# A change to a kernel

A Trainium2 kernel in raw Bass. Each change is traced through the code before it is run; then its result is given, and at the end why.

## The inputs

From the reference program:

~~~python
kernel_name = 'mk_prb_d1_jaxref_r8_455eb1'
~~~

The reference program's inputs, by name, type and shape:

~~~text
L0_attn_hidden_states: float32 [1, 1024, 512]
L0_attn_in_proj_w: float32 [18560, 512]
L0_attn_conv_w: float32 [10240, 1, 4]
L0_attn_conv_b: float32 [10240]
L0_attn_dt_bias: float32 [128]
L0_attn_A_log: float32 [128]
L0_attn_D: float32 [128]
L0_attn_norm_w: float32 [8192]
L0_attn_out_proj_w: float32 [512, 8192]
L0_ffn_c1_w: float32 [16, 512]
L0_ffn_c2_w: float32 [1792, 16]
L0_ffn_w1: float32 [1792, 512]
L0_ffn_w2t: float32 [1792, 512]
~~~

## The kernel

This version passes the check below. Parts that the changes do not touch are left out, as marked.

~~~python
from contextlib import ExitStack
import concourse.bass as bass
from concourse import mybir
F32 = mybir.dt.float32
BF16 = mybir.dt.bfloat16
F32R = mybir.dt.float32r
ALU = mybir.AluOpType
ACT = mybir.ActivationFunctionType
AX = mybir.AxisListType
P = 128
L = 1024
HID = 512
KT = HID // P
NH = 128
HD = 64
DIN = NH * HD
G = 8
N = 128
CW = 4
HG = NH // G
GC = HG * HD
XT = GC // P
WT = XT + 2
HALVES = 2
TH = L // HALVES
CH = TH // P
NT = L // P
EPS = 1e-5
INTER = 1792
BLK = 32
RANK = 16
FT = INTER // P
NBT = P // BLK
STEPS = 2 * FT
CUM = 8
PERM = 16
OUTW = 12
TABS = 3
CREDIT = 8
CB = 4
PARTS = 3
PAIRS = P // 2
SEG = PAIRS + PARTS * HG
ROWS = SEG + PARTS
FAR = -1.0e30
UNITS = HALVES * G
CELLS = UNITS * CH
PIECES = 4
AHEAD = 3
ORDER = [("x", 2), ("x", 3), ("z", 0), ("x", 4),
# ... lines 51 to 53 left out
TILES = len(ORDER)
PLACES = [[0, 1, 2, 3], [4, 5, 6, 7, 8], [9, 10, 11, 12], [13, 14, 15, 16, 17]]
def bc(ap, axis, shape):
    return ap.unsqueeze(axis).broadcast_to(shape)
def build(nc, hidden, wp, wdt, cw, cb, dt_bias, a_log, d_skip, norm_w, wout, c1, c2, w1, w2, out):
    sets = ExitStack()
    with sets:
        def sb(ctx, name, shape, dt=F32):
            return ctx.enter_context(nc.sbuf_tensor(name, shape, dt))
        def pb(ctx, name, shape, dt=F32):
            return ctx.enter_context(nc.psum_tensor(name, shape, dt))
        def sem(name):
            return sets.enter_context(nc.semaphore(name))
        cs_dram = nc.dram_tensor("cs_scratch", [PARTS, NH, L], BF16, kind="Internal").ap()
        ecs_dram = nc.dram_tensor("ecs_scratch", [NT, G, 2, XT, P], F32, kind="Internal").ap()
        tab_dram = nc.dram_tensor("tab_scratch", [HALVES, G, P, TABS * CH * HG], F32, kind="Internal").ap()
        state_dram = nc.dram_tensor("state_scratch", [G, P, GC], F32, kind="Internal").ap()
        xn_dram = nc.dram_tensor("xn_scratch", [P, 2, KT, TH], F32, kind="Internal").ap()
        whi_dram = nc.dram_tensor("whi_scratch", [G, P, XT, HID], F32, kind="Internal").ap()
        wlo_dram = nc.dram_tensor("wlo_scratch", [G, P, XT, HID], F32, kind="Internal").ap()
        rest_dram = nc.dram_tensor("rest_scratch", [P, CH * HID], F32, kind="Internal").ap()
# ... lines 75 to 105 left out
        def _(sp):
            first[0](sp)
            second[0](sp)
        @block.tensor
        def _(pe):
            first[1](pe)
            second[1](pe)
        @block.scalar
        def _(act):
            first[2](act)
            second[2](act)
        @block.gpsimd
        def _(pool):
            first[3](pool)
            second[3](pool)
        @block.vector
        def _(dve):
            first[4](dve)
            second[4](dve)
def prologue(nc, sb, sem, banks, xnp, acc, ident, upper, epsc, hidden, wdt, dt_bias, a_log, c1, c2, w1, w2,
# ... lines 126 to 128 left out
    with ExitStack() as ctx:
# ... lines 130 to 200 left out
        def split(half):
            return xnq if half else xnp
        def residual(t):
            return acc[:, t, :] if t < CH else rest[:, t - CH, :]
        def normed(t):
            return (xnz if t < CH else xn1)[:, :, (t % CH) * P:(t % CH + 1) * P]
        def total(t):
            return banks[1 + t % CH // 2][:, (t % 2) * HID:(t % 2 + 1) * HID]
        def item1(n):
            return 2 * n - 1 if n else 0
        def item2(n):
            return 2 * n + 2 if n < STEPS - 1 else 2 * n + 1
        def source(i):
            if i == 0:
                return w1[0]
            n = STEPS - 1 if i == 2 * STEPS - 1 else (i + 1) // 2 if i % 2 else i // 2 - 1
            return w1[n % FT] if i % 2 and i < 2 * STEPS - 1 else w2[n % FT]
        def flipped(t):
            if t < CH:
                return banks[t % 2][:, 0:HID]
            return banks[1][:, (t + 1) % 2 * HID:((t + 1) % 2 + 1) * HID]
        def halfbank(n):
            return inner[:, (n % 2) * TH:(n % 2 + 1) * TH]
        def sync(sp):
# ... lines 225 to 242 left out
            for i in range(AHEAD, 2 * STEPS):
# ... lines 244 to 250 left out
                n = i // 2 - OUTW - 2
                if 0 <= n < XT and i % 2 == 0:
                    sp.wait_ge(st_lo, n + 1)
                    sp.dma_start(whi_dram[0][:, n], stagh[:].bitcast(F32)).then_inc(d_st, 16)
                    sp.dma_start(wlo_dram[0][:, n], stage[:]).then_inc(d_st, 16)
                if 0 <= n < XT - 1 and i % 2 == 1:
                    sp.wait_ge(d_st, 32 * (n + 1))
                    sp.dma_start(stage[:], wout[0][:, n + 1]).then_inc(d_raw, 16)
# ... lines 259 to 266 left out
        def gpsimd(pool):
            def low(i):
                pool.wait_ge(s_hi, i + 1)
                pool.tensor_tensor(wxp[:, i % 2, 1], wxs[:, i % AHEAD], wxp[:, i % 2, 0], ALU.subtract).then_inc(s_lo, 1)
            def low_tile(k):
                pool.wait_ge(w_hi, CREDIT + k + 1)
                pool.tensor_tensor(wxp[:, k % 2, 1], wxs[:, k % AHEAD], wxp[:, k % 2, 0], ALU.subtract).then_inc(w_lo, 1)
            def low_hidden(n):
                pool.wait_ge(s_hh, n + 1)
                if n >= 2:
                    pool.wait_ge(s_o, n - 1)
                pool.tensor_tensor(hmp[:, n % 2, 1], hm[:, n % 2], hmp[:, n % 2, 0], ALU.subtract).then_inc(s_hl, 1)
            pool.sem_inc(w_lo, CREDIT)
            pool.memset(ident[:], 0.0).then_inc(s_pool, 1)
            pool.memset(upper[:], 1.0).then_inc(s_pool, 1)
# ... lines 282 to 351 left out
        def scalar(act):
            def high(i):
                act.wait_ge(d_f[i % AHEAD], 16 * (i // AHEAD + 1))
                if i == 2:
                    act.wait_ge(s_in, 1)
                elif i > 2 and i % 2:
                    act.wait_ge(s_in, (i - 1) // 2 + 1)
                elif i > 2:
                    act.wait_ge(s_o, (i - 2) // 2)
                act.activation(wxp[:, i % 2, 0], wxs[:, i % AHEAD], ACT.Copy).then_inc(s_hi, 1)
            def high_tile(k):
                act.wait_ge(d_w[k], 16)
                act.wait_ge(s_o, STEPS - 1 + k)
                act.activation(wxp[:, k % 2, 0], wxs[:, k % AHEAD], ACT.Copy).then_inc(w_hi, 1)
            def copy_mask(n):
                act.wait_ge(s_mt, n + 1)
                if n >= 2:
                    act.wait_ge(s_hm, n - 1)
                act.activation(maskT[:, n % 2], turned, ACT.Copy).then_inc(s_mc, 1)
            def high_hidden(n):
                act.wait_ge(s_hm, n + 1)
                if n >= 2:
                    act.wait_ge(s_o, n - 1)
                act.activation(hmp[:, n % 2, 0], hm[:, n % 2], ACT.Copy).then_inc(s_hh, 1)
            act.sem_inc(w_hi, CREDIT)
            def spread(half):
                part = slice(half * CH, (half + 1) * CH)
                act.wait_ge(s_bn, 2 * CH * (half + 1))
                act.activation(rstd[:, part], mv[:, part, 1], ACT.Sqrt, bias=epsc[:, 0:1]).then_inc(s_std, 1)
            def turned_x(t):
                act.wait_ge(s_xt, t + 1)
                act.activation(normed(t), flipped(t).rearrange("p (k c) -> p k c", k=KT), ACT.Copy).then_inc(s_xnT, 1)
            def part_x(half):
                act.wait_ge(s_xnT, CH * (half + 1))
                act.activation(split(half)[:, 0], (xn1 if half else xnz)[:], ACT.Copy).then_inc(s_part, 1)
            def ranks(half):
                act.wait_ge(s_r, half + 1)
                act.activation(tT[:, half * TH:(half + 1) * TH], banks[3][0:RANK, half * TH:(half + 1) * TH],
                               ACT.Copy).then_inc(s_rc, 1)
# ... lines 391 to 460 left out
        def vector(dve):
# ... lines 462 to 479 left out
            def hidden_units(n):
                dve.wait_ge(s_mc, n + 1)
                dve.wait_ge(s_in, n + 1)
                if n >= 2:
                    dve.wait_ge(s_hh, n - 1)
                    dve.wait_ge(s_hl, n - 1)
                dve.scalar_tensor_tensor(out=hm[:, n % 2], in0=halfbank(n), scalar=0.0, in1=maskT[:, n % 2],
                                         op0=ALU.max, op1=ALU.mult).then_inc(s_hm, 1)
            def add_up(half):
                for t in range(half * CH, (half + 1) * CH):
                    dve.wait_ge(s_o, (half + 1) * FT)
                    dve.wait_ge(s_xn, NT)
                    dve.tensor_tensor(residual(t), total(t), residual(t), ALU.add).then_inc(s_add, 1)
# ... lines 493 to 543 left out
            def measure(t):
                dve.wait_ge(s_hid[t], 16)
                dve.bn_stats(stats[:, t, :], residual(t)).then_inc(s_bn, 1)
                dve.wait_ge(s_bn, 2 * t + 1)
                dve.bn_aggr(mv[:, t, :], stats[:, t, :]).then_inc(s_bn, 1)
            def invert(half):
                part = slice(half * CH, (half + 1) * CH)
                dve.wait_ge(s_std, half + 1)
                dve.reciprocal(rstd[:, part], rstd[:, part]).then_inc(s_rstd, 1)
                dve.wait_ge(s_rstd, half + 1)
            def normalize(t):
                if t >= 2:
                    dve.wait_ge(s_xt, t - 1)
                dve.tensor_scalar(xn[:, t % 2, :], residual(t), mv[:, t, 0:1], rstd[:, t:t + 1],
                                  ALU.subtract, ALU.mult).then_inc(s_xn, 1)
            def add_bias(half):
                dve.wait_ge(s_dtm, half + 1)
                dve.tensor_tensor(v[:, half * CH:(half + 1) * CH, :],
                                  banks[2][:, half * 512:(half + 1) * 512].rearrange("p (t h) -> p t h", t=CH),
                                  bc(dtb[:], 1, [P, CH, NH]), ALU.add).then_inc(s_v, 1)
# ... lines 564 to 598 left out
            dve.wait_ge(s_add, NT)
            dve.sem_inc(left, 1)
        def tensor(pe):
            def gate(n):
                half, f = n // FT, n % FT
                if n:
                    pe.wait_ge(s_m, 4 * n - 2)
                for c in range(CH):
                    t = half * CH + c
                    last = pe.matmul(gates[:, c * P:(c + 1) * P], tT[:, t * P:(t + 1) * P], c2s[:, f * P:(f + 1) * P],
                                     start=True, stop=True)
                last.then_inc(s_gate, 1)
            def inward(n):
                half, i = n // FT, item1(n)
                pe.wait_ge(s_lo, i + 1)
                if n % FT == 0:
                    pe.wait_ge(s_split, half + 1)
                if n >= 2:
                    pe.wait_ge(s_hm, n - 1)
                for kk in range(KT):
                    for a, b in ((0, 0), (0, 1), (1, 0)):
                        last = pe.matmul(halfbank(n), wxp[:, i % 2, a, kk, :], split(half)[:, b, kk, :],
                                         start=kk == 0 and a + b == 0, stop=kk == KT - 1 and a == 1)
                last.then_inc(s_in, 1)
            def turn(n):
                pe.wait_ge(s_pick, n + 1)
                if n:
                    pe.wait_ge(s_mc, n)
                if CUM <= n - 2 < CUM + NT:
                    pe.wait_ge(s_cs, 3 * (n - 2 - CUM) + 2)
                if PERM <= n - 2 < PERM + NT:
                    pe.wait_ge(s_trc, n - 1 - PERM)
                for c in range(CH):
                    last = pe.transpose(turned[:, c * P:(c + 1) * P], mask[:, n % 2, c, :], identb[:])
                last.then_inc(s_mt, 1)
            def outward(n):
                half, f, i = n // FT, n % FT, item2(n)
                pe.wait_ge(s_lo, i + 1)
                pe.wait_ge(s_hl, n + 1)
                if n == FT:
                    pe.wait_ge(s_add, CH)
                flat = [wxp[:, i % 2, b].rearrange("p k c -> p (k c)") for b in range(2)]
                for c in range(CH):
                    for a, b in ((0, 0), (0, 1), (1, 0)):
                        last = pe.matmul(total(half * CH + c), hmp[:, n % 2, a, c * P:(c + 1) * P], flat[b],
                                         start=f == 0 and a + b == 0, stop=f == FT - 1 and a == 1)
                last.then_inc(s_o, 1)
            def cumulate(n):
                t = n - CUM
                pe.wait_ge(s_mc, n + 2)
                if t:
                    pe.wait_ge(s_cs, 3 * t)
                pe.wait_ge(s_sp, 3)
                for a in range(2):
                    last = pe.matmul(spare[:, a * P:(a + 1) * P], upper[:, a, :], v[:, t, :], start=True, stop=True)
                last.then_inc(s_csm, 1)
            def turn_sums(n):
# ... lines 656 to 666 left out
                last.then_inc(s_tr, 1)
            pe.sem_inc(t_mm, CREDIT)
            pe.wait_ge(s_const, 4)
            def flip(t):
                pe.wait_ge(s_xn, t + 1)
                if t >= 2:
                    pe.wait_ge(s_xnT, t - 1)
                for k in range(KT):
                    last = pe.transpose(flipped(t)[:, k * P:(k + 1) * P], xn[:, t % 2, k * P:(k + 1) * P], ident[:])
                last.then_inc(s_xt, 1)
            def to_rank(half):
                pe.wait_ge(s_xnT, CH * (half + 1))
                for k in range(KT):
                    last = pe.matmul(banks[3][0:RANK, half * TH:(half + 1) * TH], c1s[:, k, :],
                                     (xn1 if half else xnz)[:, k, :], start=k == 0, stop=k == KT - 1)
                last.then_inc(s_r, 1)
            def steps_of(half):
                for c in range(CH):
                    t = half * CH + c
                    for k in range(KT):
                        last = pe.matmul(banks[2][:, t * P:(t + 1) * P], normed(t)[:, k, :], wdts[:, k, :],
                                         start=k == 0, stop=k == KT - 1)
                last.then_inc(s_dtm, 1)
# ... lines 690 to 714 left out
                    turn(n + 1)
                if n == 0:
                    pe.wait_ge(s_v, 2)
                outward(n)
                if CUM <= n < CUM + NT:
                    cumulate(n)
                if PERM <= n < PERM + NT:
                    turn_sums(n)
            for k in range(2):
                pe.wait_ge(w_lo, CREDIT + k + 1)
                pe.wait_ge(s_hm, STEPS - 1 + k)
                for kk in range(KT):
                    for a, b in ((0, 0), (0, 1), (1, 0)):
                        last = pe.matmul(halfbank(k), wxp[:, k % 2, a, kk, :], xnp[:, b, kk, :],
                                         start=kk == 0 and a + b == 0, stop=kk == KT - 1 and a == 1)
                last.then_inc(t_mm, 1)
        return sync, tensor, scalar, gpsimd, vector
def scan(nc, sb, sem, banks, wxs, wxp, segl, segr, d_w, xnp, acc, ident, upper, epsc, wp, cws, cbs, nws,
         dch, d_const, d_saved, d_rest, left, w_hi, w_lo, t_mm, shared, cs_dram, ecs_dram, tab_dram, rest_dram,
         state_dram, out):
    stage, stagh, wout, whi_dram, wlo_dram, xn_dram, d_raw, st_sc, st_hi, st_lo, d_st = shared
    with ExitStack() as ctx:
        xT = [sb(ctx, f"xT{p}", [P, WT, TH]) for p in range(2)]
        gT = [sb(ctx, f"gT{p}", [P, XT, TH]) for p in range(2)]
        wosh = sb(ctx, "wosh", [P, XT, HID], F32R)
        wosl = sb(ctx, "wosl", [P, XT, HID], F32R)
        conv = sb(ctx, "conv", [P, CB, TH])
        halo = sb(ctx, "halo", [P, G, WT, CW - 1])
        before = sb(ctx, "before", [P, WT, CW - 1])
        tab = sb(ctx, "tab", [P, 2, TABS, CH, HG])
        M = sb(ctx, "M", [P, HG, P])
        S = sb(ctx, "S", [P, GC])
        xdt = sb(ctx, "xdt", [P, 2, GC])
        xdec = sb(ctx, "xdec", [P, GC])
        ecs = sb(ctx, "ecs", [P, XT, P])
        yh = sb(ctx, "yh", [P, XT, P], F32R)
        yl = sb(ctx, "yl", [P, XT, P], F32R)
        ya = sb(ctx, "ya", [P, XT, P])
        ys = sb(ctx, "ys", [P, P])
        gb = sb(ctx, "gb", [P, 2, P])
        one = sb(ctx, "one", [P, 1])
        nhalf = sb(ctx, "nhalf", [P, 1])
        var = sb(ctx, "var", [P, 2])
        rn = sb(ctx, "rn", [P, 2])
        d_cs, d_state_in, d_spill = (sem(x) for x in ("d_cs", "d_state_in", "d_spill"))
        d_wh = [sem(f"d_wh{n}") for n in range(PIECES)]
        d_wl = [sem(f"d_wl{n}") for n in range(PIECES)]
        d_xn = [sem(f"d_xn{n}") for n in range(KT)]
        xn_free = sem("xn_free")
        d_out, d_acc_in = sem("d_out"), sem("d_acc_in")
        d_ecs = sem("d_ecs")
        d_tab = [sem(f"d_tab{p}") for p in range(2)]
        built = sem("built")
        tap_d, conv_step, conv_d, silu_d, z_d = (
            sem(x) for x in ("tap_d", "conv_step", "conv_d", "silu_d", "z_d"))
        yo_mm, st_mm, xt_mm, yd_mm, sa_mm, sb_mm, g_mm, o_mm, q_mm = (
            sem(x) for x in ("yo_mm", "st_mm", "xt_mm", "yd_mm", "sa_mm", "sb_mm", "g_mm", "o_mm", "q_mm"))
        e_a, e_b, y_sq, y_hi, y_lo = (sem(x) for x in ("e_a", "e_b", "y_sq", "y_hi", "y_lo"))
        s_mul, s_add, u1_d, u2_d, u3_d, y_d, x_dt, x_dec, g_cp, m_mul, y_s, r_v, acc_d = (
            sem(x) for x in ("s_mul", "s_add", "u1_d", "u2_d", "u3_d", "y_d", "x_dt", "x_dec", "g_cp", "m_mul",
                             "y_s", "r_v", "acc_d"))
        y_rn, skip_d = sem("y_rn"), sem("skip_d")
        halo_step, halo_d = sem("halo_step"), sem("halo_d")
        tb, X, Y, Z = banks
        CONVS = [sum(kind == "x" for kind, _ in ORDER[:n]) for n in range(TILES + 1)]
        def done(n):
            return n + CREDIT
        def place(q):
            u = q // CH
            return u, u // G, u % G, q % CH
        def tiles_of(q):
            u, _, _, c = place(q)
            if u + 1 == UNITS:
                return []
            return [(u + 1) * TILES + n for n in PLACES[c]]
        def tile(k):
            u = k // TILES
            kind, j = ORDER[k % TILES]
            return u, u // G, u % G, kind, j
        def convs(k):
            return k // TILES * WT + CONVS[k % TILES]
        def gates(k):
            return k - convs(k)
        def fresh(q):
            _, half, _, c = place(q)
            return half == 0 and c == 0
        def spreads(q):
            return sum(not fresh(p) for p in range(q + 1))
        def squares(q):
            return xdt[:, q % 2].rearrange("p (t i) -> p t i", t=XT)
        def slices(q):
            u, half, g, c = place(q)
            if half or g + 1 == G:
                return []
            return [(g + 1) * XT + 2 * c + r for r in range(2)]
        def closes(q):
            return G * TILES - 1 in tiles_of(q)
        def dead(q):
            _, half, _, c = place(q)
            return half == HALVES - 1 and c == CH - 1
        def tokens(q):
            c = q % CH
            return slice(c * P, (c + 1) * P)
        def bank(k):
            return tb[:, (k % 2) * TH:(k % 2 + 1) * TH]
        def into(q):
            if q // CH + 1 < UNITS:
                return Y[:, 512:512 + HID]
            return tb[:, q % 2 * TH:q % 2 * TH + HID]
        def sync(sp):
            def load_tile(k):
                if k < UNITS * TILES:
                    u, _, g, _, _ = tile(k)
                    sp.wait_ge(w_lo, done(k - AHEAD + 1))
                    sp.dma_start(wxs[:, k % AHEAD], wp[g, k % TILES]).then_inc(d_w[k % AHEAD], 16)
            def load_tab(u):
                half, g = u // G, u % G
                sp.wait_ge(s_add, done((u - 1) * CH))
                sp.dma_start(tab[:, u % 2].rearrange("p a c h -> p (a c h)"), tab_dram[half, g]
                             ).then_inc(d_tab[u % 2], 16)
                for m in range(PARTS):
                    sp.dma_start(segl[PAIRS + m * HG:PAIRS + (m + 1) * HG, u % 2],
                                 cs_dram[m, g * HG:(g + 1) * HG, half * TH:(half + 1) * TH].rearrange(
                                     "h (c t) -> h c t", c=CH)).then_inc(d_tab[u % 2], 16)
            def spill(u):
                sp.wait_ge(s_add, done((u + 1) * CH))
                sp.dma_start(state_dram[u % G], S[:]).then_inc(d_spill, 16)
            def load_state(u):
                q = u * CH
                sp.wait_ge(yo_mm, done(q))
                sp.wait_ge(s_add, done(q))
                sp.wait_ge(d_spill, 16 * G)
                sp.dma_start(S[:], state_dram[u % G]).then_inc(d_state_in, 16)
            def fetch(n):
                sp.wait_ge(d_st, 32 * n)
                sp.dma_start(stage[:], wout[n // XT][:, n % XT]).then_inc(d_raw, 16)
            def keep(n):
                sp.wait_ge(st_lo, n + 1)
                sp.dma_start(whi_dram[n // XT][:, n % XT], stagh[:].bitcast(F32)).then_inc(d_st, 16)
                sp.dma_start(wlo_dram[n // XT][:, n % XT], stage[:]).then_inc(d_st, 16)
            def other_half():
                for kk in range(KT // 2):
                    sp.wait_ge(xn_free, kk + 1)
                    sp.dma_start(xnp[:, :, kk].bitcast(F32), xn_dram[:, :, kk]).then_inc(d_xn[kk], 16)
            def leave(q):
                _, half, _, c = place(q)
                t = half * CH + c
                sp.wait_ge(acc_d, done(q + 1))
                sp.dma_start(out[t * P:(t + 1) * P, :], acc[:, c, :]).then_inc(d_out, 16)
            def renew(q):
                c = q % CH
                sp.wait_ge(d_rest, 16)
                sp.wait_ge(d_out, 16 * (c + 1))
                sp.dma_start(acc[:, c, :], rest_dram[:, c * HID:(c + 1) * HID]).then_inc(d_acc_in, 16)
            load_tile(AHEAD + 1)
            sp.wait_ge(left, 1)
            sp.wait_ge(d_saved, 16 * (3 + HALVES))
            load_tab(0)
            for k in range(AHEAD + 2, TILES + AHEAD + 2):
                load_tile(k)
            for q in range(CELLS):
                u, half, g, c = place(q)
                if c == 1 and u + 1 < UNITS:
                    load_tab(u + 1)
                if c == CH - 1 and half == 0:
                    spill(u)
                if c == CH - 1 and u + 1 < UNITS and u + 1 >= G:
                    load_state(u + 1)
                if q >= 2 and (q - 2) // CH == G - 1:
                    renew(q - 2)
                two = slices(q)
                if q == 0:
                    fetch(two[0])
                for i, k in enumerate(tiles_of(q)):
                    if i == 3 and closes(q):
                        other_half()
                    load_tile(k + 2 + AHEAD)
                    if two and i == 1:
                        keep(two[0])
                        fetch(two[1])
                    if two and i == 3:
                        keep(two[1])
                        if slices(q + 1):
                            fetch(slices(q + 1)[0])
                if q and (q - 1) // CH % G == G - 1:
                    leave(q - 1)
            leave(CELLS - 1)
            sp.wait_ge(d_out, 16 * NT)
            sp.wait_ge(d_spill, 16 * G)
        def tensor(pe):
            for s in (yo_mm, st_mm, xt_mm, yd_mm, sa_mm, sb_mm, g_mm, o_mm, q_mm):
                pe.sem_inc(s, CREDIT)
            def project(k):
                pe.wait_ge(w_lo, done(k + 1))
# ... lines 909 to 913 left out
                for kk in range(KT):
                    if k == G * TILES:
                        pe.wait_ge(d_xn[kk], 16)
                    for a, b in ((0, 0), (0, 1), (1, 0)):
                        last = pe.matmul(bank(k), wxp[:, k % 2, a, kk, :], xnp[:, b, kk, :],
                                         start=kk == 0 and a + b == 0, stop=kk == KT - 1 and a == 1)
                    if k == G * TILES - 1 and kk < KT - 1:
                        last.then_inc(xn_free, 1)
                last.then_inc(t_mm, 1)
            def from_state(q):
                u, half, g, c = place(q)
                if fresh(q):
                    pe.sem_inc(yo_mm, 1)
                    return
                if c == 0:
# ... lines 929 to 932 left out
                pe.wait_ge(x_dt, done(q + 1))
                pe.wait_ge(x_dec, done(q + 1))
                for t in range(XT):
                    last = pe.matmul(Z[:, t * P:(t + 1) * P], S[:, t * P:(t + 1) * P], xT[u % 2][:, 1, tokens(q)],
                                     start=True, stop=True)
                last.then_inc(yo_mm, 1)
            def into_state(q):
                if dead(q):
                    pe.sem_inc(st_mm, 1)
                    return
                pe.wait_ge(x_dec, done(q + 1))
                pe.wait_ge(g_cp, done(q + 1))
                pe.wait_ge(e_b, done(q + 1))
                for b in range(2):
                    last = pe.matmul(X[:, b * 512:(b + 1) * 512], gb[:, 1, :], xdec[:, b * 512:(b + 1) * 512],
                                     start=True, stop=True)
                last.then_inc(st_mm, 1)
            def turn_x(q):
                u, _, _, c = place(q)
                pe.wait_ge(u1_d, done(q))
                pe.wait_ge(x_dec, done(q))
                if c == 0:
                    pe.wait_ge(silu_d, done(u * WT + XT))
                for t in range(XT):
                    last = pe.transpose(Z[:, t * P:(t + 1) * P], xT[u % 2][:, 2 + t, tokens(q)], ident[:])
                last.then_inc(xt_mm, 1)
            def diagonal(q):
                pe.wait_ge(m_mul, done(q + 1))
                pe.wait_ge(x_dt, done(q + 1))
                if q // CH + 1 < UNITS or q % CH == 0:
                    pe.wait_ge(acc_d, done(q))
                else:
                    pe.wait_ge(r_v, done(q))
                for h in range(HG):
                    part = slice(h % 2 * HD, (h % 2 + 1) * HD)
                    last = pe.matmul(Y[part, h // 2 * P:(h // 2 + 1) * P], xdt[:, q % 2, h * HD:(h + 1) * HD], M[:, h, :],
                                     start=True, stop=True)
                last.then_inc(yd_mm, 1)
            def segment(q, n):
                for b in range(2):
                    head = n * (HG // 2) + b * (HG // 4)
                    last = pe.matmul(X[:, b * 512:(b + 1) * 512], segl[:, q // CH % 2, q % CH],
                                     segr[:, head:head + HG // 4, :].rearrange("p h t -> p (h t)"),
                                     start=True, stop=True)
                last.then_inc(sb_mm if n else sa_mm, 1)
            def segment_a(q):
                u, _, _, c = place(q)
                if c == 0:
                    pe.wait_ge(d_tab[u % 2], (u // 2 + 1) * 16 * (1 + PARTS))
                pe.wait_ge(d_cs, 16 * (q + 1))
                pe.wait_ge(s_add, done(q))
                pe.wait_ge(e_b, done(q))
                segment(q, 0)
            def segment_b(q):
                pe.wait_ge(e_a, done(q + 1))
                segment(q, 1)
            def gram(q):
                u, _, _, c = place(q)
                pe.wait_ge(u3_d, done(q))
                if c == 0:
                    pe.wait_ge(silu_d, done((u + 1) * WT))
                pe.matmul(Y[:, 0:P], xT[u % 2][:, 0, tokens(q)], xT[u % 2][:, 1, tokens(q)], start=True, stop=True)
                pe.transpose(Y[:, P:2 * P], xT[u % 2][:, 0, tokens(q)], ident[:]).then_inc(g_mm, 1)
            def project_out(q):
                u, _, _, c = place(q)
                y_out = into(q)
                def low_weights():
                    for t in range(XT):
                        pe.wait_ge(d_wl[t * PIECES // XT], 16 * (u + 1))
                        last = pe.matmul(y_out, yh[:, t, :], wosl[:, t, :], start=False, stop=c == 0 and t == XT - 1)
                    return last
                if q // CH + 1 == UNITS:
                    if q % CH == 0:
                        pe.wait_ge(conv_d, done(convs(UNITS * TILES)))
                        pe.wait_ge(z_d, done(gates(UNITS * TILES)))
                    pe.wait_ge(acc_d, done(q - 1))
                for t in range(XT):
                    if q + 1 == CELLS:
                        pe.wait_ge(y_hi, done(q + 1 + t // (XT // 2)))
                    else:
                        pe.wait_ge(y_hi, done(q + 1))
                    pe.wait_ge(d_wh[t * PIECES // XT], 16 * (u + 1))
                    pe.matmul(y_out, yh[:, t, :], wosh[:, t, :], start=t == 0, stop=False)
                if q + 1 == CELLS:
                    square_sum(q)
                if c:
                    low_weights()
                pe.wait_ge(y_lo, done(q + 1 if q + 1 < CELLS else q + 2))
                for t in range(XT):
                    last = pe.matmul(y_out, yl[:, t, :], wosh[:, t, :],
                                     start=False, stop=c > 0 and t == XT - 1)
                if c == 0:
                    last = low_weights()
                last.then_inc(o_mm, 1)
            def square_sum(q):
                pe.wait_ge(y_s, done(q + 1))
                pe.matmul(Y[:, 2 * P:2 * P + 1], ys[:], one[:], start=True, stop=True).then_inc(q_mm, 1)
            for k in range(TILES):
                if k == 8:
                    segment_a(0)
                if k == 13:
                    segment_b(0)
                if k == 14:
                    turn_x(0)
                if k >= 2:
                    project(k)
            pe.wait_ge(built, 2)
            gram(0)
            from_state(0)
            into_state(0)
            turn_x(1)
            for q in range(CELLS):
                ks = tiles_of(q)
                more = q + 1 < CELLS
                for k in ks[0:2]:
                    project(k)
                diagonal(q)
                if more:
                    segment_a(q + 1)
                for k in ks[2:3]:
                    project(k)
                if more:
                    from_state(q + 1)
                for k in ks[3:4]:
                    project(k)
                if closes(q):
                    for k in ks[4:]:
                        project(k)
                if more:
                    segment_b(q + 1)
                    gram(q + 1)
                project_out(q)
                if more:
                    square_sum(q)
                if not closes(q):
                    for k in ks[4:]:
                        project(k)
                if more:
                    into_state(q + 1)
                if q + 2 < CELLS:
                    turn_x(q + 2)
        def scalar(act):
            for s in (tap_d, silu_d, z_d, e_a, e_b, y_sq, y_hi, skip_d):
                act.sem_inc(s, CREDIT)
            act.wait_ge(d_const, 16 * 5)
            def load_row(q):
                if q < CELLS:
                    _, half, g, c = place(q)
                    t0 = (half * CH + c) * P
                    act.wait_ge(sb_mm, done(q))
                    act.dma_start(segr[SEG:], cs_dram[:, g * HG:(g + 1) * HG, t0:t0 + P]).then_inc(d_cs, 16)
            def load_ecs(q):
                if q < CELLS and not fresh(q):
                    _, half, g, c = place(q)
                    act.wait_ge(u2_d, done(q))
                    for e in range(2):
                        act.dma_start(ecs[e * HD:(e + 1) * HD].rearrange("p t i -> p (t i)"),
                                      bc(ecs_dram[half * CH + c, g, e].rearrange("t i -> (t i)"), 0, [HD, XT * P])
                                      ).then_inc(d_ecs, 16)
            def load_high(u):
                act.wait_ge(o_mm, done(u * CH))
                act.wait_ge(d_st, 32 * XT * min(u + 1, G))
                for n in range(PIECES):
                    part = slice(n * XT // PIECES, (n + 1) * XT // PIECES)
                    act.dma_start(wosh[:, part].bitcast(F32), whi_dram[u % G][:, part]).then_inc(d_wh[n], 16)
            def load_low(u):
                for n in range(PIECES):
                    part = slice(n * XT // PIECES, (n + 1) * XT // PIECES)
                    act.dma_start(wosl[:, part].bitcast(F32), wlo_dram[u % G][:, part]).then_inc(d_wl[n], 16)
            def other_half():
                for kk in range(KT // 2, KT):
                    if kk < KT - 1:
                        act.wait_ge(xn_free, kk + 1)
                    else:
                        act.wait_ge(t_mm, done(G * TILES))
                    act.dma_start(xnp[:, :, kk].bitcast(F32), xn_dram[:, :, kk]).then_inc(d_xn[kk], 16)
            def refine(n):
                act.wait_ge(d_raw, 16 * (n + 1))
                act.activation(stage[:], stage[:], ACT.Copy, scale=nws[:, n // XT, n % XT:n % XT + 1]).then_inc(st_sc, 1)
                act.wait_ge(st_sc, n + 1)
                act.activation(stagh[:], stage[:], ACT.Copy).then_inc(st_hi, 1)
            def high(k):
                if k < UNITS * TILES:
                    act.wait_ge(d_w[k % AHEAD], 16 * (k // AHEAD + 1))
                    act.wait_ge(t_mm, done(k - 1))
                    act.activation(wxp[:, k % 2, 0], wxs[:, k % AHEAD], ACT.Copy).then_inc(w_hi, 1)
            def tap(k):
                _, _, g, _, j = tile(k)
                n = convs(k)
                act.wait_ge(t_mm, done(k + 1))
                act.wait_ge(silu_d, done(n + 1 - CB))
                act.activation(conv[:, n % CB], bank(k), ACT.Identity, scale=cws[:, g, j, CW - 1:CW],
                               bias=cbs[:, g, j:j + 1]).then_inc(tap_d, 1)
            def gate(k):
                u, _, _, _, j = tile(k)
                act.wait_ge(t_mm, done(k + 1))
                if j == 0:
                    act.wait_ge(o_mm, done((u - 1) * CH))
                act.activation(gT[u % 2][:, j, :], bank(k), ACT.Silu).then_inc(z_d, 1)
            def leave_bank(k):
                if tile(k)[3] == "x":
                    tap(k)
                else:
                    gate(k)
                high(k + 2)
            def silu(k):
                u, _, _, kind, j = tile(k)
                if kind == "x":
                    n = convs(k)
                    act.wait_ge(conv_d, done(n + 1))
                    if n == WT:
                        act.wait_ge(d_rest, 16)
                    if n % WT == 0:
                        act.wait_ge(y_d, done((u - 1) * CH))
                    act.activation(xT[u % 2][:, j, :], conv[:, n % CB], ACT.Silu).then_inc(silu_d, 1)
            def exp_a(q):
                act.wait_ge(sa_mm, done(q + 1))
                act.wait_ge(yd_mm, done(q))
                act.activation(M[:, 0:HG // 2].rearrange("p h t -> p (h t)"), X[:], ACT.Exp).then_inc(e_a, 1)
            def exp_b(q):
                act.wait_ge(sb_mm, done(q + 1))
                act.activation(M[:, HG // 2:].rearrange("p h t -> p (h t)"), X[:], ACT.Exp).then_inc(e_b, 1)
            def skip(q):
                u, _, g, c = place(q)
                act.wait_ge(y_d, done(q))
                if c == 0:
                    act.wait_ge(silu_d, done(u * WT + XT))
                for t in range(XT):
                    last = act.activation(ya[:, t, :], xT[u % 2][:, 2 + t, tokens(q)], ACT.Copy, scale=dch[:, g, t:t + 1])
                last.then_inc(skip_d, 1)
            def square(q):
                u, _, _, _ = place(q)
                act.wait_ge(y_d, done(q + 1 if q + 1 < CELLS else q + 2))
                act.wait_ge(y_s, done(q))
                act.activation(squares(q), gT[u % 2][:, :, tokens(q)], ACT.Square).then_inc(y_sq, 1)
            def high_y(q):
                u, _, _, _ = place(q)
                act.wait_ge(o_mm, done(q))
                if q + 1 < CELLS:
                    act.wait_ge(y_d, done(q + 1))
                    act.activation(yh[:], gT[u % 2][:, :, tokens(q)], ACT.Copy).then_inc(y_hi, 1)
                else:
                    for n in range(2):
                        part = slice(n * XT // 2, (n + 1) * XT // 2)
                        act.wait_ge(y_d, done(q + 1 + n))
                        act.activation(yh[:, part], gT[u % 2][:, part, tokens(q)], ACT.Copy).then_inc(y_hi, 1)
# ... lines 1179 to 1196 left out
            load_ecs(1)
            for q in range(CELLS):
                ks = tiles_of(q)
                more = q + 1 < CELLS
                two = slices(q)
                fill = q % CH == 0 and q > 0
                for k in tiles_of(q - 1)[3:] if q else []:
                    silu(k)
                if fill:
                    load_high(q // CH)
                for k in ks[0:1]:
                    leave_bank(k)
                if q and more:
                    load_ecs(q + 1)
                if fill:
# ... lines 1212 to 1247 left out
        def gpsimd(pool):
            pool.wait_ge(d_const, 16 * 5)
            for s in (u2_d, y_lo, y_rn, halo_step, halo_d):
                pool.sem_inc(s, CREDIT)
            def low(k):
                if k < UNITS * TILES:
                    pool.wait_ge(w_hi, done(k + 1))
                    pool.tensor_tensor(wxp[:, k % 2, 1], wxs[:, k % AHEAD], wxp[:, k % 2, 0],
                                       ALU.subtract).then_inc(w_lo, 1)
            def combine(g):
                pool.wait_ge(conv_d, done((g + 1) * WT))
                pool.tensor_tensor(before[:, :, 0:2], halo[:, g, :, 1:], bc(cws[:, g, :, 1], 2, [P, WT, 2]),
                                   ALU.mult).then_inc(halo_step, 1)
                pool.tensor_tensor(before[:, :, 2], halo[:, g, :, 2], cws[:, g, :, 2], ALU.mult).then_inc(halo_step, 1)
                pool.wait_ge(halo_step, done(4 * g + 2))
                pool.tensor_tensor(halo[:, g], halo[:, g], bc(cws[:, g, :, 0], 2, [P, WT, CW - 1]),
                                   ALU.mult).then_inc(halo_step, 1)
                pool.wait_ge(halo_step, done(4 * g + 3))
                pool.tensor_tensor(halo[:, g, :, 0:2], halo[:, g, :, 0:2], before[:, :, 0:2], ALU.add).then_inc(halo_step, 1)
                pool.wait_ge(halo_step, done(4 * g + 4))
                pool.tensor_tensor(halo[:, g, :, 0], halo[:, g, :, 0], before[:, :, 2], ALU.add).then_inc(halo_d, 1)
            def join(q):
                pool.wait_ge(u1_d, done(q + 1))
                pool.wait_ge(skip_d, done(q + 1))
                if fresh(q):
                    pool.sem_inc(u2_d, 1)
                else:
                    pool.tensor_tensor(ya[:], ya[:], ecs[:], ALU.add).then_inc(u2_d, 1)
            def low_y(q):
                u, _, _, _ = place(q)
                pool.wait_ge(o_mm, done(q))
                if q + 1 < CELLS:
                    pool.wait_ge(y_hi, done(q + 1))
                    pool.tensor_tensor(yl[:], gT[u % 2][:, :, tokens(q)], yh[:], ALU.subtract).then_inc(y_lo, 1)
# ... lines 1282 to 1287 left out
            def rest_of(n):
                pool.wait_ge(st_hi, n + 1)
                pool.tensor_tensor(stage[:].bitcast(F32R), stage[:], stagh[:], ALU.subtract).then_inc(st_lo, 1)
            def rnorm(q):
                pool.wait_ge(r_v, done(q + 1))
                pool.wait_ge(acc_d, done(q - 1))
                pool.tensor_tensor(rn[:, q % 2:q % 2 + 1], var[:, q % 2:q % 2 + 1], nhalf[:], ALU.pow).then_inc(y_rn, 1)
            pool.wait_ge(left, 1)
            pool.memset(one[:], 1.0).then_inc(built, 1)
            pool.memset(nhalf[:], -0.5).then_inc(built, 1)
            for k in range(TILES):
                low(k + 2)
            join(0)
            for q in range(CELLS):
                two = slices(q)
                for k in tiles_of(q)[:2]:
# ... lines 1304 to 1309 left out
                for k in tiles_of(q)[3 if closes(q) else 2:4]:
                    low(k + 2)
                if q + 2 == CELLS:
                    join(q + 1)
                rnorm(q)
                if two:
                    rest_of(two[1])
                if q + 2 < CELLS:
                    join(q + 1)
                u, half, g, c = place(q)
                if c == 0 and half == 0:
                    combine(g)
                for k in tiles_of(q)[4:]:
                    low(k + 2)
        def vector(dve):
            for s in (conv_step, conv_d, s_mul, s_add, u1_d, u3_d, y_d, x_dt, x_dec, g_cp, m_mul, y_s, r_v, acc_d):
                dve.sem_inc(s, CREDIT)
            dve.wait_ge(d_const, 16 * 5)
            def convolve(k):
                u, half, g, kind, j = tile(k)
                if kind == "z":
                    return
                n = convs(k)
                dve.wait_ge(tap_d, done(n + 1))
                if half == 0:
                    dve.tensor_copy(halo[:, g, j, :], bank(k)[:, TH - (CW - 1):])
                else:
                    dve.wait_ge(halo_d, done(g + 1))
                    dve.tensor_tensor(conv[:, n % CB, 0:CW - 1], conv[:, n % CB, 0:CW - 1], halo[:, g, j, :], ALU.add)
                for i in range(CW - 1):
                    back = CW - 1 - i
                    if i:
                        dve.wait_ge(conv_step, done(2 * n + i))
                    last = dve.scalar_tensor_tensor(out=conv[:, n % CB, back:], in0=bank(k)[:, 0:TH - back],
                                                    scalar=cws[:, g, j, i:i + 1], in1=conv[:, n % CB, back:],
                                                    op0=ALU.mult, op1=ALU.add)
                    last.then_inc(conv_step if i < CW - 2 else conv_d, 1)
            def heads(ap):
                return ap.rearrange("p (h d) -> p h d", h=HG)
            def scale_state(q):
                u, half, g, c = place(q)
                if fresh(q) or dead(q):
                    return
                if c == 0:
                    dve.wait_ge(d_state_in, 16 * (g + 1))
                else:
                    dve.wait_ge(s_add, done(q))
                dve.wait_ge(yo_mm, done(q + 1))
                dve.tensor_tensor(heads(S), heads(S), bc(tab[:, u % 2, 2, c], 2, [P, HG, HD]), ALU.mult).then_inc(s_mul, 1)
            def add_state(q):
                _, _, g, _ = place(q)
                if dead(q):
                    dve.sem_inc(s_mul, 1)
                    dve.sem_inc(s_add, 1)
                    return
                dve.wait_ge(st_mm, done(q + 1))
                if fresh(q):
                    dve.wait_ge(yo_mm, done(q))
                    if g:
                        dve.wait_ge(d_spill, 16 * g)
                    dve.sem_inc(s_mul, 1)
                    dve.tensor_copy(S[:], X[:]).then_inc(s_add, 1)
                else:
                    dve.wait_ge(s_mul, done(q + 1))
                    dve.tensor_tensor(S[:], X[:], S[:], ALU.add).then_inc(s_add, 1)
            def decay_off(q):
                if fresh(q):
                    dve.sem_inc(u1_d, 1)
                    return
                dve.wait_ge(yo_mm, done(q + 1))
                dve.wait_ge(d_ecs, 32 * spreads(q))
                past = ecs[:].rearrange("p t i -> p (t i)")
                dve.tensor_tensor(past, Z[:], past, ALU.mult).then_inc(u1_d, 1)
            def add_diagonal(q):
                dve.wait_ge(yd_mm, done(q + 1))
                dve.wait_ge(u2_d, done(q + 1))
                if q + 1 < CELLS:
                    dve.tensor_tensor(ya[:].rearrange("p t i -> p (t i)"), Y[:], ya[:].rearrange("p t i -> p (t i)"),
                                      ALU.add).then_inc(u3_d, 1)
                    return
                for n in range(2):
                    part = slice(n * XT // 2, (n + 1) * XT // 2)
                    dve.tensor_tensor(ya[:, part].rearrange("p t i -> p (t i)"), Y[:, n * 512:(n + 1) * 512],
                                      ya[:, part].rearrange("p t i -> p (t i)"), ALU.add).then_inc(u3_d, 1)
                    gate_part(q, n)
            def gate_part(q, n):
                u, _, _, _ = place(q)
                part = slice(n * XT // 2, (n + 1) * XT // 2)
                dve.wait_ge(u3_d, done(q + 1 + n))
                g = gT[u % 2][:, part, tokens(q)]
                dve.tensor_tensor(g, ya[:, part], g, ALU.mult).then_inc(y_d, 1)
            def gate(q):
                u, _, _, c = place(q)
                if q + 1 == CELLS:
                    return
                if c == 0:
                    dve.wait_ge(z_d, done((u + 1) * XT))
                dve.wait_ge(u3_d, done(q + 1))
                g = gT[u % 2][:, :, tokens(q)]
                dve.tensor_tensor(g, ya[:], g, ALU.mult).then_inc(y_d, 1)
            def scale_x(q):
                u, _, _, c = place(q)
                if c == 0:
                    dve.wait_ge(d_tab[u % 2], (u // 2 + 1) * 16 * (1 + PARTS))
                dve.wait_ge(xt_mm, done(q + 1))
                dve.wait_ge(yd_mm, done(q - 1))
                dve.tensor_tensor(heads(xdt[:, q % 2]), heads(Z[:]), bc(tab[:, u % 2, 0, c], 2, [P, HG, HD]),
                                  ALU.mult).then_inc(x_dt, 1)
                dve.wait_ge(st_mm, done(q))
                dve.tensor_tensor(heads(xdec[:]), heads(Z[:]), bc(tab[:, u % 2, 1, c], 2, [P, HG, HD]),
                                  ALU.mult).then_inc(x_dec, 1)
            def take_gram(q):
                dve.wait_ge(g_mm, done(q + 1))
                dve.wait_ge(st_mm, done(q))
                dve.wait_ge(m_mul, done(q))
                dve.tensor_tensor(gb[:].rearrange("p a c -> p (a c)"), Y[:, 0:2 * P],
                                  upper[:].rearrange("p a c -> p (a c)"), ALU.mult).then_inc(g_cp, 1)
            def weigh(q, n):
                dve.wait_ge(e_b if n else e_a, done(q + 1))
                dve.wait_ge(g_cp, done(q + 1))
                hs = slice(n * (HG // 2), (n + 1) * (HG // 2))
                last = dve.scalar_tensor_tensor(out=M[:, hs], in0=M[:, hs], scalar=1.0,
                                                in1=bc(gb[:, 0, :], 1, [P, HG // 2, P]), op0=ALU.min, op1=ALU.mult)
                if n:
                    last.then_inc(m_mul, 1)
            def sum_tiles(q):
                dve.wait_ge(y_sq, done(q + 1))
                dve.wait_ge(q_mm, done(q))
                dve.tensor_reduce(ys[:], squares(q).rearrange("p t i -> p i t"), AX.X, ALU.add).then_inc(y_s, 1)
            def variance(q):
                dve.wait_ge(q_mm, done(q + 1))
                dve.tensor_scalar(var[:, q % 2:q % 2 + 1], Y[:, 2 * P:2 * P + 1], 1.0 / GC, EPS,
                                  ALU.mult, ALU.add).then_inc(r_v, 1)
            def add_out(q):
                _, half, g, c = place(q)
                if half == 1 and g == 0:
                    dve.wait_ge(d_acc_in, 16 * (c + 1))
                dve.wait_ge(o_mm, done(q + 1))
                dve.wait_ge(y_rn, done(q + 1))
                dve.scalar_tensor_tensor(out=acc[:, c, :], in0=into(q), scalar=rn[:, q % 2:q % 2 + 1],
                                         in1=acc[:, c, :], op0=ALU.mult, op1=ALU.add).then_inc(acc_d, 1)
            for k in range(TILES):
                convolve(k)
                if k == 14:
                    scale_x(0)
            take_gram(0)
            weigh(0, 0)
            weigh(0, 1)
            decay_off(0)
            add_state(0)
            scale_x(1)
            for q in range(CELLS):
                ks = tiles_of(q)
                more = q + 1 < CELLS
                for k in ks[0:2]:
                    convolve(k)
                add_diagonal(q)
                gate(q)
                for k in ks[2:3]:
                    convolve(k)
                if more:
                    decay_off(q + 1)
                    scale_state(q + 1)
                    take_gram(q + 1)
                    weigh(q + 1, 0)
                sum_tiles(q)
                for k in ks[3:4]:
                    convolve(k)
                if more:
                    weigh(q + 1, 1)
                variance(q)
                for k in ks[4:]:
                    convolve(k)
                if more:
                    add_state(q + 1)
                if q + 2 < CELLS:
                    scale_x(q + 2)
                add_out(q)
        return sync, tensor, scalar, gpsimd, vector
def kernel(**inputs):
    import numpy as np
    import concourse.bacc as bacc
    from concourse.bass_utils import run_bass_kernel_spmd
    def arr(name):
        return np.asarray(inputs["L0_" + name])
    w = arr("attn_in_proj_w")
    conv_dim = DIN + 2 * G * N
    def by_group(a):
        rest = a.shape[1:]
        x = a[:DIN].reshape(G, XT, P, *rest)
        b = a[DIN:DIN + G * N].reshape(G, 1, P, *rest)
        c = a[DIN + G * N:DIN + 2 * G * N].reshape(G, 1, P, *rest)
        return np.concatenate([b, c, x], axis=1)
    wx = by_group(w[DIN:DIN + conv_dim])
    wz = w[:DIN].reshape(G, XT, P, HID)
    wp = np.stack([(wx if kind == "x" else wz)[:, j] for kind, j in ORDER], axis=1)
    arrays = {
        "hidden": arr("attn_hidden_states").reshape(L, HID),
        "wp": wp.reshape(G, TILES, P, KT, P).transpose(0, 1, 4, 3, 2),
        "wdt": w[DIN + conv_dim:].reshape(NH, KT, P).transpose(2, 1, 0),
        "cw": by_group(arr("attn_conv_w").reshape(conv_dim, CW)).transpose(2, 0, 1, 3).reshape(P, G, WT * CW),
        "cb": by_group(arr("attn_conv_b")).transpose(2, 0, 1),
        "dt_bias": arr("attn_dt_bias"),
        "a_log": arr("attn_A_log"),
        "d_skip": arr("attn_D").reshape(G, XT, 2).transpose(2, 0, 1),
        "norm_w": arr("attn_norm_w").reshape(G, XT, P).transpose(2, 0, 1),
        "wout": arr("attn_out_proj_w").reshape(HID, G, XT, P).transpose(1, 3, 2, 0),
        "c1": arr("ffn_c1_w").reshape(RANK, KT, P).transpose(2, 1, 0),
        "c2": arr("ffn_c2_w").transpose(1, 0),
        "w1": arr("ffn_w1").reshape(FT, P, KT, P).transpose(0, 3, 2, 1),
        "w2": arr("ffn_w2t").reshape(FT, P, KT, P),
    }
    arrays = {k: np.ascontiguousarray(v) for k, v in arrays.items()}
    nc = bacc.Bacc("TRN2", target_bir_lowering=False, num_devices=1)
    args = [nc.dram_tensor(k, v.shape, mybir.dt.from_np(v.dtype), kind="ExternalInput").ap() for k, v in arrays.items()]
    out = nc.dram_tensor("out", (L, HID), F32, kind="ExternalOutput").ap()
    build(nc, *args, out)
    r = run_bass_kernel_spmd(nc, [arrays], core_ids=[0])
    return r.results[0]["out"].reshape(1, L, HID)
~~~

## The check

Each version is built for the chip and then run in the instruction-level simulator with its race detector on. The run must end, and the outputs must be finite and agree with the reference within bounds. A version can fail by a data race, a semaphore race, a deadlock, NaN or inf, wrong values, a read of memory that it has not written, or a refusal by the build. The simulator fills memory that was never written with NaN and refuses most reads of bytes that still belong to an earlier tile.

## Change 1, to the kernel above

~~~diff
--- before.py
+++ after.py
@@ -807,6 +807,8 @@
             if half or g + 1 == G:
                 return []
             return [(g + 1) * XT + 2 * c + r for r in range(2)]
+        def last_unit(q):
+            return q // CH + 1 == UNITS
         def closes(q):
             return G * TILES - 1 in tiles_of(q)
         def dead(q):
@@ -1025,6 +1027,14 @@
                     last = low_weights()
                 last.then_inc(o_mm, 1)
             def square_sum(q):
+                if last_unit(q):
+                    pe.wait_ge(y_sq, done(q + 1))
+                    if q + 1 < CELLS:
+                        pe.wait_ge(g_cp, done(q + 2))
+                    for t in range(XT):
+                        last = pe.matmul(Y[:, 2 * P:2 * P + 1], squares(q)[:, t, :], one[:], start=t == 0, stop=t == XT - 1)
+                    last.then_inc(q_mm, 1)
+                    return
                 pe.wait_ge(y_s, done(q + 1))
                 pe.matmul(Y[:, 2 * P:2 * P + 1], ys[:], one[:], start=True, stop=True).then_inc(q_mm, 1)
             for k in range(TILES):
@@ -1413,6 +1423,8 @@
                     dve.wait_ge(d_tab[u % 2], (u // 2 + 1) * 16 * (1 + PARTS))
                 dve.wait_ge(xt_mm, done(q + 1))
                 dve.wait_ge(yd_mm, done(q - 1))
+                if q >= 2 and last_unit(q - 2):
+                    dve.wait_ge(q_mm, done(q - 1))
                 dve.tensor_tensor(heads(xdt[:, q % 2]), heads(Z[:]), bc(tab[:, u % 2, 0, c], 2, [P, HG, HD]),
                                   ALU.mult).then_inc(x_dt, 1)
                 dve.wait_ge(st_mm, done(q))
@@ -1433,6 +1445,9 @@
                 if n:
                     last.then_inc(m_mul, 1)
             def sum_tiles(q):
+                if last_unit(q):
+                    dve.sem_inc(y_s, 1)
+                    return
                 dve.wait_ge(y_sq, done(q + 1))
                 dve.wait_ge(q_mm, done(q))
                 dve.tensor_reduce(ys[:], squares(q).rearrange("p t i -> p i t"), AX.X, ALU.add).then_inc(y_s, 1)
~~~

### Trace

1. The diff, in order.
 - Hunk 1 adds `last_unit(q)`, a Python predicate. UNITS = 2 * 8 = 16, CH = 4, CELLS = 64, so it holds for q = 60..63.
 - Hunk 2, `square_sum` in that unit: waits on `y_sq` and `g_cp`, XT = 8 matmuls from `squares(q)` (`xdt[:, q % 2]`) and `one` into `Y[:, 256:257]`, one increment of `q_mm`.
 - Hunk 3, `scale_x(q)`: an extra wait on `q_mm` when q - 2 is in the last unit.
 - Hunk 4, `sum_tiles`: in the last unit the waits on `y_sq` and `q_mm` and the reduce into `ys` go, and `dve.sem_inc(y_s, 1)` stands in.

2. Shapes and arithmetic. GC = 16 * 64 = 1024, and `squares(q)` rearranges `xdt[:, q % 2]` to [128, 8, 128]. Slice t is [128, 128] F32 in SBUF as stationary operand, and `one` is [128, 1] F32 as moving operand. The output is [128 tokens, 1] in PSUM, one fp32 column. The old path formed ys[p, i] as the sum over t, then summed over p. The new one sums over p per t and accumulates over t, giving the same total up to rounding. `variance` still scales by 1/GC. All operands are legal for TensorE.

3. Accumulation bits. The t = 0 matmul has `start=True` and the seven others False. The Trainium skill's PSUM page says that such a first matmul clears the bits, not the data, over the whole 2 KiB bank, and later ones add where the bit is set. Could this break an open group? Gram's two results in `Y[:, 0:256]` are single closed writes. The output projection of the last unit uses `into(q)`, which for q // 4 + 1 = 16 is `tb[:, q % 2 * 512 ...]`, not Y. For q = 63 the call sits inside `project_out`, with a group open in `tb[:, 512:1024]`; it is a separate tensor from Y, so those bits survive.

4. Does `xdt` hold the squares before PE reads it? `square(q)` writes it with `.then_inc(y_sq, 1)`, after CREDIT = 8. For q = 60 the wait is done(61) = 69, reached only after square(60), the 61st. For q = 63 it is 72, the 64th. `one` comes from the pool, and PE passed `built` >= 2 before `gram(0)`. The reads are covered.

5. Is a reader of `xdt` still active when `square(q)` overwrites it? It waits for `y_d` at done(q + 1), or done(65) for q = 63. `y_d` follows `u3_d`, which follows `yd_mm` of diagonal(q). So the matmul that read xdt has finished.

6. Next overwrite of what PE now reads: `scale_x(q + 2)`. For q = 60 it is scale_x(62), whose new wait is `q_mm` >= done(61) = 69. That value arrives with the last of the eight matmuls of square_sum(60). Scale_x(63) asks for 70, from square_sum(61). Cells 62 and 63 have no scale_x two cells later. In addition `variance(q)` waits for the same value earlier in the DVE program.

7. Y bank 0 against DVE reads. `take_gram(q + 1)` reads `Y[:, 0:256]` in the same bank. Formerly the `y_s` wait implied it, because sum_tiles(q) follows take_gram(q + 1) on DVE. Now the wait is `g_cp` >= done(q + 2): for q = 60, 70, the 62nd take_gram, which is take_gram(61). That is the right one. For q = 62, 72 is take_gram(63). For q = 63 no gram follows. There, could add_diagonal(63) still read Y? square(63) needs `y_d` >= done(65), reached by both gate parts, each after its `u3_d`; both reads are finished.

8. Could add_diagonal(q), q = 60..62, overlap the new writes? `gram(q + 1)` precedes on PE and waits `u3_d` >= done(q + 1). It cannot. Could variance(q - 1) still read column 256? diagonal(q) waits `r_v` >= done(q) for q = 61..63; for q = 60 it waits `acc_d` >= done(60), and add_out(59) needs `y_rn`, which needs `r_v` of 59. After square_sum(q), variance(q) reads on `q_mm` >= done(q + 1), incremented only on the last matmul; matmuls complete in program order according to the skill's TensorE page.

9. `y_s` changes from an increment on a reduce to a sequencer increment. Can that of sum_tiles(60) fire before reduce(59) has finished, satisfying square_sum(59) with the wrong one? Square_sum(59) wants 68. DVE runs variance(59) before reaching cell 60, and it waits for `q_mm` >= 68, which comes only after PE passed its `y_s` wait. So the value 68 is the reduce's and 69 comes later. Within cells 60..63 the only printed waiter is `square(q)` at done(q): 69, 70, 71 for q = 61, 62, 63. All increments come from the DVE in order.

10. What did that wait protect in `square(61)`? It writes xdt half 1, while the new PE reader of cell 60 uses half 0. Square(62) writes half 0: scale_x(62) rewrote it after `q_mm` 69, and diagonal(62) read it before `y_d` 71. Thus no overlap with square_sum(60).

11. The waits removed from DVE. After sum_tiles(60) come weigh(61, 1), which waits on `e_b` and `g_cp`, and variance(60), which waits on `q_mm` 69. The weigh touches M and gb only. No `ys` writer runs in these cells; its last reader is square_sum(59), and nothing overwrites it. No printed access leaned on the dropped `y_sq` wait.

12. Deadlock. PE at square_sum(60) needs square(60) and take_gram(61). The old version needed both through sum_tiles(60). Square(60) needs `y_s` 68 and `y_d` 69, both earlier. Take_gram(61) needs gram(61), issued before project_out(60), and `st_mm` done(61) and `m_mul` done(61), both of cell 60. Scale_x(62) waits for a value variance(60) already required. For q = 63, square(63) wants `y_s` 71 from sum_tiles(62) and `y_d` 73 from DVE work needing only diagonal(63), which PE issued before project_out(63). The order of square and high_y on ACT is left out, but the old chain had the same PE-to-square dependency. No new cycle.

13. Weighing. The riskiest new access is PE writing column 256 of Y bank 0 while DVE may read the gram from that bank; `pe.wait_ge(g_cp, done(q + 2))` closes it. The second, reuse of `xdt`, is closed by the `q_mm` wait in `scale_x`. The count at the unit's edge closes through variance(59). The remaining risk lies in left-out lines of the scalar and pool streams that might use `y_s`. The forecast is a pass.

Verdict before the run: it passes the check (chance of passing: 90 in 100).

### Result

The version passed the check.

## Why change 1 passed

A near version failed with a data race:

~~~text
PsumBankConflict: PSUM bank conflict (core 0): PE WRITE(bank2) and the earlier DVE READ(bank2) both use PSUM bank 4, partitions 0-31, and nothing orders them: the earlier instruction is DVE instruction #1664 and engine PE is only synchronized with DVE instructions through #1661.
Prior Instruction I-23466 : DVE TensorTensor wait:S[m_mul]>=69 out=[dt.float32@gb_set:[[256, 128], [1, 256]]] in=[dt.float32@bank2_set:[[1024, 128], [1, 256]], dt.float32@upper_set:[[256, 128], [1, 256]]] op=AluOpType.mult  update:S[g_cp]++1
[cut]
~~~

From that version to this one:

~~~diff
--- before.py
+++ after.py
@@ -1030,4 +1030,6 @@
                 if last_unit(q):
                     pe.wait_ge(y_sq, done(q + 1))
+                    if q + 1 < CELLS:
+                        pe.wait_ge(g_cp, done(q + 2))
                     for t in range(XT):
                         last = pe.matmul(Y[:, 2 * P:2 * P + 1], squares(q)[:, t, :], one[:], start=t == 0, stop=t == XT - 1)
~~~

The new column sum could most easily have broken in the PSUM bank shared with the gram. In the last unit, `square_sum(q)` no longer waits on `y_s`. That wait had ordered PE behind `take_gram(q + 1)`, because `sum_tiles(q)` follows it on DVE. Now `pe.wait_ge(g_cp, done(q + 2))` does so: for q = 60 it asks for 70, which `take_gram(61)` gives.

The near version lacks that line. Its message names a DVE TensorTensor reading bank2 columns 0 to 255 with `wait:S[m_mul]>=69`. That is `take_gram(61)`, since done(61) = 69, so the PE write is likely `square_sum(60)` into `Y[:, 2 * P:2 * P + 1]`. The columns are disjoint but the PSUM bank, number 4, is the same. The rule comes from the message and agrees with the Trainium skill's PSUM page: two engines may not be in one bank and quadrant unordered. `y_sq` does not imply the gram read.

The other risks close too. `variance(59)` waits for `q_mm` 68 before DVE can issue the bare `y_s` increment. `diagonal(q)` frees the column through `acc_d` or `r_v`. `xdt` is rewritten by `scale_x(62)` only after `q_mm` 69. Eight matmuls with one start form a sound sum in an otherwise closed bank.

On a chip. No chip run of this version is shown, and a pass in the simulator leaves that open.

The trace in hindsight. The forecast was right. Step 7 decided it, naming the gram read in the same bank and the wait at 70 that orders it; the near run confirms that pair's DVE side. Step 12 is false where it says `y_d` 73 comes from "DVE work needing only diagonal(63)". `add_diagonal(63)` also waits on `u2_d` at done(64) = 72, hence on `join(63)`, with `u1_d` 72 and `skip_d` 72. The PE work behind `u1_d`, `from_state(63)`, is issued before `project_out(63)`, so no printed cycle arises. Step 12's order of `square` and `high_y` and step 13's doubt about unseen `y_s` waiters rested on left-out lines; the pass settles these for the simulator.

To carry over. When a reduction moves from DVE to PE and its semaphore wait goes, list the DVE reads of the same PSUM bank that the old wait ordered by program order, and check that each has a wait with the right count.
